# A change to a kernel

A Trainium2 kernel in raw Bass. Each change is traced through the code before it is run; then its result is given, and at the end why.

## The inputs

From the reference program:

~~~python
kernel_name = 'mk_macaron_d2_jaxref_r8_f5cf4f'
~~~

The reference program's inputs, by name, type and shape:

~~~text
L0_attn_x: float32 [16, 256, 128]
L0_attn_Wqa: float32 [128, 64]
L0_attn_Wqb: float32 [64, 128]
L0_attn_Wkva: float32 [128, 32]
L0_attn_Wkvb: float32 [32, 64]
L0_attn_Wout: float32 [128, 128]
L0_attn_bout: float32 [128]
L0_ffn_w_gate: float32 [352, 128]
L0_ffn_w_up: float32 [352, 128]
L0_ffn_w_down: float32 [128, 352]
L1_attn_Wqkv: float32 [128, 384]
L1_attn_bqkv: float32 [384]
L1_attn_Wout: float32 [128, 128]
L1_attn_bout: float32 [128]
L1_ffn_router_w: float32 [8, 128]
L1_ffn_w_gate: float32 [8, 128, 512]
L1_ffn_w_up: float32 [8, 128, 512]
L1_ffn_w_down: float32 [8, 512, 128]
~~~

## The kernel

This version passes the check below. Parts that the changes do not touch are left out, as marked.

~~~python
from contextlib import ExitStack
import numpy as np
import concourse.bass as bass
from concourse import mybir
F32 = mybir.dt.float32
BF16 = mybir.dt.bfloat16
I32 = mybir.dt.int32
ALU = mybir.AluOpType
ACT = mybir.ActivationFunctionType
AX = mybir.AxisListType
P = 128
D = 128
B, S = 16, 256
NT = B * S // P
EPS = 1e-5
I0 = 352
BLK = 16
NBX, NBH = D // BLK, I0 // BLK
HC = [(0, 128), (128, 128), (256, 96)]
EXPO, HALF = 0x7F800000, 0x00400000
MAGIC = 1.5 * 2.0 ** 22
NUDGE = 1.0 - 2.0 ** -22
H, DH = 16, 8
SL = 64
QL, KVL = 64, 32
NEG = -1e30
NE, FF = 8, 512
FC = FF // P
GT = 4
NG = NT // GT
RING = 4
NS = 72
UN = 24
TABLES = P + 2 * P + 3 * 384
NL = NS + RING
assert NS % UN == 0 and UN % RING == 0 and NS >= (2 * NT * P + NE * (P - 1)) // P
CR = 2
ROUND = 1.5 * 2.0 ** 23
def ds(start, n):
    return slice(start, start + n) if isinstance(start, int) else bass.ds(start, n)
class Chain:
    def __init__(self, eng, sem):
        self.eng, self.sem, self.base, self.n = eng, sem, 0, 0
    def did(self, ins):
        ins.then_inc(self.sem, 1)
        self.n += 1
    def settle(self):
        self.wait_ge(self.sem, self.base + self.n)
    def wait_ge(self, sem, value):
        self.eng.wait_ge(sem, value)
    def run(self, ins):
        self.did(ins)
        self.settle()
    def enter(self, i, per_pass):
        self.start = self.base + self.n
        self.base, self.n, self.per_pass = self.start + i * per_pass, 0, per_pass
    def leave(self, passes):
        assert self.n == self.per_pass, (self.n, self.per_pass)
        self.base, self.n = self.start + passes * self.per_pass, 0
def quantise(nc, ch, src, t, cols, free=None, read=None):
    c = slice(*cols)
    b = slice(cols[0] // BLK, cols[1] // BLK)
    nb = (cols[1] - cols[0]) // BLK
    blocks = src[:, c].rearrange("p (n k) -> p n k", k=BLK)
    amax, scale, inv, xn, mg = t["amax"][:, b], t["scale"][:, b], t["inv"][:, b], t["xn"][:, c], t["mg"][:, c]
    v = nc.vector
    ch.run(v.tensor_reduce(amax, blocks, AX.X, ALU.max, apply_absolute_value=True))
    if free:
        ch.wait_ge(*free)
    ch.run(v.tensor_scalar(scale, amax, 1.0 / 6.0, 1e-12, ALU.mult, ALU.max))
    ch.run(v.reciprocal(inv, scale))
    ch.run(v.tensor_scalar(inv, inv, NUDGE * 2.0 ** 22, None, ALU.mult))
    last = v.tensor_tensor(xn.rearrange("p (n k) -> p n k", k=BLK), blocks,
                           inv.unsqueeze(2).broadcast_to([P, nb, BLK]), ALU.mult)
    if read:
        last.then_inc(read[0], 1)
        ch.wait_ge(*read)
    else:
        ch.run(last)
    ch.run(v.tensor_scalar(mg.bitcast(I32), xn.bitcast(I32), 0x7FFFFFFF, None, ALU.bitwise_and))
    ch.run(v.tensor_scalar(mg, mg, MAGIC, None, ALU.max))
    return v.scalar_tensor_tensor(xn, xn, 2.0 ** -22, mg, ALU.mult, ALU.add)
def split_bias(v, ch, k):
    ch.did(v.memset(k.bias[:, :], 0.0))
    ch.run(v.tensor_copy(k.bpart[:, :], k.bload[:, :]))
    ch.did(v.tensor_copy(k.bias[0:1, :], k.bpart[0:1, :]))
    ch.run(v.tensor_tensor(k.bload[:, :], k.bload[:, :], k.bpart[:, :], ALU.subtract))
    ch.run(v.tensor_copy(k.bpart[:, :], k.bload[:, :]))
    ch.did(v.tensor_copy(k.bias[32:33, :], k.bpart[32:33, :]))
    ch.run(v.tensor_tensor(k.bload[:, :], k.bload[:, :], k.bpart[:, :], ALU.subtract))
    return v.tensor_copy(k.bias[64:65, :], k.bload[64:65, :])
QD = 6
def dequantise(nc, out, t, cols, minus, done):
    c = slice(*cols)
    b = slice(cols[0] // BLK, cols[1] // BLK)
    nb = (cols[1] - cols[0]) // BLK
    q = t["mg"][:, c]
    nc.gpsimd.tensor_tensor(q, t["xn"][:, c], t["mg"][:, c], ALU.subtract).then_inc(minus[0], 1)
    nc.gpsimd.wait_ge(*minus)
    nc.gpsimd.tensor_tensor(out[:, c].rearrange("p (n k) -> p n k", k=BLK), q.rearrange("p (n k) -> p n k", k=BLK),
                            t["scale"][:, b].unsqueeze(2).broadcast_to([P, nb, BLK]), ALU.mult).then_inc(done, 1)
class Stats:
    def __init__(self, k):
        self.k = k
        self.var = k.sem("variances_ready")
        self.std = k.sem("square_roots_ready")
        self.ready = k.sem("statistics_ready")
    def vector(self, eng, ch, phase):
        k, v = self.k, self.k.nc.vector
        me, ve, mo, vo = (k.bn[:, :, c] for c in (1, 2, 4, 5))
        ch.did(v.tensor_tensor(k.mean[:, :], me, mo, ALU.add))
        ch.did(v.tensor_tensor(k.nt[:, :], me, mo, ALU.subtract))
        ch.run(v.tensor_tensor(k.veps[:, :], ve, vo, ALU.add))
        ch.did(v.tensor_scalar(k.mean[:, :], k.mean[:, :], 0.5, None, ALU.mult))
        ch.did(v.tensor_scalar(k.veps[:, :], k.veps[:, :], 1.0 / D, EPS, ALU.mult, ALU.add))
        ch.run(v.tensor_tensor(k.nt[:, :], k.nt[:, :], k.nt[:, :], ALU.mult))
        v.scalar_tensor_tensor(k.veps[:, :], k.nt[:, :], 0.25, k.veps[:, :], ALU.mult, ALU.add).then_inc(self.var, 1)
        eng.wait_ge(self.std, phase + 1)
        ch.run(v.reciprocal(k.rstd[:, :], k.std[:, :]))
        ch.run(v.tensor_tensor(k.nt[:, :], k.rstd[:, :], k.rstd[:, :], ALU.mult))
        ch.run(v.tensor_tensor(k.nt[:, :], k.nt[:, :], k.veps[:, :], ALU.mult))
        ch.run(v.tensor_scalar(k.nt[:, :], k.nt[:, :], -0.5, 1.5, ALU.mult, ALU.add))
        ch.run(v.tensor_tensor(k.rstd[:, :], k.rstd[:, :], k.nt[:, :], ALU.mult))
        v.scalar_tensor_tensor(k.nmr[:, :], k.mean[:, :], -1.0, k.rstd[:, :], ALU.mult, ALU.mult).then_inc(self.ready, 1)
    def scalar(self, eng, phase):
        k = self.k
        eng.wait_ge(self.var, phase + 1)
        k.nc.scalar.activation(k.std[:, :], k.veps[:, :], ACT.Sqrt).then_inc(self.std, 1)
def bn_stats(k, tile):
    return k.nc.vector.bn_stats(k.bn[:, ds(tile, 1), :], k.X[:, ds(tile, 1), :])
def normalise(k, tile, out):
    return k.nc.vector.tensor_scalar(out, k.X[:, ds(tile, 1), :], k.mean[:, ds(tile, 1)],
                                     k.rstd[:, ds(tile, 1)], ALU.subtract, ALU.mult)
class Ffn:
    N = NT // 2
    XC, HC_, ALL = (0, 2 * D), (2 * D, 2 * D + 2 * I0), (0, 2 * D + 2 * I0)
    def __init__(self, k, run):
        self.k, self.run = k, run
# ... lines 139 to 153 left out
        self.s_added = k.sem("ffn_added")
    def rounds(self, eng, fn, ch=None, per=0):
        n = self.N
        fn(0, True, False, False)
        fn(1, True, False, False)
        fn(2, True, True, False)
        with eng.Fori(3, n - 1) as z:
            if ch:
                ch.enter(z - 3, per)
# ... lines 163 to 168 left out
    def cols(self, x, h):
        return self.ALL if x and h else self.XC if x else self.HC_
    def vector(self, eng, ch):
        k, v = self.k, self.k.nc.vector
        x0, q0 = self.x0, self.q0
        def fn(z, x, h, back):
            if h:
                eng.wait_ge(self.s_silu, x0 + z - 1)
                v.tensor_tensor(k.xh[:, 2 * D:].rearrange("p (a b) -> p a b", a=2), k.sg[:, :, :],
                                k.PS[:, 2:4, 0:I0], ALU.mult).then_inc(self.s_h, 1)
                eng.wait_ge(self.s_h, x0 + z - 1)
            if x:
                eng.wait_ge(self.s_xn, x0 + z + 1)
            free = (self.s_scaled, q0 + z) if not isinstance(z, int) or z or self.run else None
            quantise(k.nc, ch, k.xh, k.qt, self.cols(x, h), free,
                     (self.s_xn_read, x0 + z + 1) if x else None).then_inc(self.s_rounded, 1)
            if back:
                self.add(eng, z - 3)
        self.rounds(eng, fn, ch, QD)
        self.add(eng, self.N - 1)
    def add(self, eng, i):
        k, v = self.k, self.k.nc.vector
        eng.wait_ge(self.s_y_ps, self.x0 + i + 1)
        v.scalar_tensor_tensor(k.X[:, ds(2 * i, 2), :], k.PS[:, 7, 0:256].rearrange("p (a b) -> p a b", a=2),
                               0.5, k.X[:, ds(2 * i, 2), :], ALU.mult, ALU.add).then_inc(self.s_added, 1)
        eng.wait_ge(self.s_added, self.x0 + i + 1)
        for j in range(2):
            bn_stats(k, 2 * i + j)
    def gpsimd(self, eng, ch):
        k = self.k
        x0, q0 = self.x0, self.q0
        def fn(z, x, h, back):
            eng.wait_ge(self.s_rounded, q0 + z + 1)
            if x and (not isinstance(z, int) or z or self.run):
                eng.wait_ge(self.s_xqT_ps, x0 + z)
            if back or (h and self.run):
                eng.wait_ge(self.s_hqT_ps, x0 + z - 2)
            dequantise(k.nc, k.xhq, k.qt, self.cols(x, h), (self.s_minus, q0 + z + 1), self.s_scaled)
        self.rounds(eng, fn)
    def tensor(self, eng):
        k, t = self.k, self.k.nc.tensor
        x0, q0 = self.x0, self.q0
        def fn(z, x, h, back):
            eng.wait_ge(self.s_scaled, q0 + z + 1)
            if x:
                for j in range(2):
                    last = t.transpose(k.PS[:, 4, j * P:(j + 1) * P], k.xhq[:, j * D:(j + 1) * D], k.ident[:, :])
                last.then_inc(self.s_xqT_ps, 1)
            if h:
                for j in range(2):
                    for c, (o, w) in enumerate(HC):
                        o += 2 * D + j * I0
                        last = t.transpose(k.PS[0:w, 5 + j, c * P:(c + 1) * P], k.xhq[:, o:o + w], k.ident[:, :])
                last.then_inc(self.s_hqT_ps, 1)
            if x:
                eng.wait_ge(self.s_xqT, x0 + z + 1)
                if not isinstance(z, int) or z or self.run:
                    eng.wait_ge(self.s_h, x0 + z)
                for j in range(2):
                    for w, bank in ((0, 0), (1, 2)):
                        last = t.matmul(k.PS[:, bank + j, 0:I0], k.xqT[:, j * P:(j + 1) * P], k.wguT[:, w, :],
                                        start=True, stop=True)
                last.then_inc(self.s_gu_ps, 1)
            if h:
                eng.wait_ge(self.s_hqT, x0 + z - 1)
                if back:
                    eng.wait_ge(self.s_added, x0 + z - 2)
                for j in range(2):
                    for c, (o, w) in enumerate(HC):
                        last = t.matmul(k.PS[:, 7, j * D:(j + 1) * D], k.hqT[0:w, j, c, :], k.wdT[0:w, c, :],
                                        start=c == 0, stop=c == 2)
                last.then_inc(self.s_y_ps, 1)
        self.rounds(eng, fn)
    def scalar(self, eng):
        k, s = self.k, self.k.nc.scalar
        x0, n = self.x0, self.N
        def normalised(i):
            for j in range(2):
                ins = s.activation(k.xh[:, j * D:(j + 1) * D], k.X[:, ds(2 * i + j, 1), :].squeeze(1), ACT.Identity,
                                   bias=k.nmr[:, ds(2 * i + j, 1)], scale=k.rstd[:, ds(2 * i + j, 1)])
            ins.then_inc(self.s_xn, 1)
        eng.wait_ge(self.k.sem("statistics_ready"), self.phase + 1)
        normalised(0)
        def fn(z, x, h, back):
            if x:
                if not (isinstance(z, int) and z == n - 1):
                    eng.wait_ge(self.s_xn_read, x0 + z + 1)
                    normalised(z + 1)
                eng.wait_ge(self.s_xqT_ps, x0 + z + 1)
                if not isinstance(z, int) or z or self.run:
                    eng.wait_ge(self.s_gu_ps, x0 + z)
                s.activation(k.xqT[:, :], k.PS[:, 4, 0:256], ACT.Copy).then_inc(self.s_xqT, 1)
            if h:
                eng.wait_ge(self.s_hqT_ps, x0 + z - 1)
                if back:
                    eng.wait_ge(self.s_y_ps, x0 + z - 2)
                s.activation(k.hqT[:, :, 0:2, :].rearrange("p a b c -> p a (b c)"), k.PS[:, 5:7, 0:256], ACT.Copy)
                s.activation(k.hqT[0:96, :, 2, :], k.PS[0:96, 5:7, 256:384], ACT.Copy).then_inc(self.s_hqT, 1)
            if x:
                eng.wait_ge(self.s_gu_ps, x0 + z + 1)
                if not isinstance(z, int) or z or self.run:
                    eng.wait_ge(self.s_h, x0 + z)
                s.activation(k.sg[:, :, :], k.PS[:, 0:2, 0:I0], ACT.Silu).then_inc(self.s_silu, 1)
        self.rounds(eng, fn)
class Attention:
    def __init__(self, k, run, low_rank):
        self.k, self.low, self.run = k, low_rank, run
# ... lines 276 to 317 left out
        self.before, self.bank, self.cleared = None, 2, None
    LOW_ORDER = [(2, "split", 1), (5, "s", 7), (3, "nat", 2), (5, "pv", 2), (3, "nat", 3), (3, "nat", 4),
# ... lines 320 to 324 left out
    FULL_ORDER = [(5, "back"), (5, "norm"), (4, "s", 2), (3, "nat", 6), (3, "nat", 7), (4, "s", 3), (5, "oT"),
# ... lines 326 to 330 left out
    BUFFERED = ("xT", "proj", "s", "nat", "back")
    SMALL = ("low", "mT", "oT", "y")
    STEPS, FIRST, PASSES = B + 5, 7, 3
    def read(self, name, a, b):
        return {"s": (self.s_p, 8 * b + a + 1), "nat": (self.s_nat_read, 8 * b + a + 1),
                "back": (self.s_o, b + 1), "xT": (self.s_xnT, b + 1),
                "proj": (self.s_r, b + 1), "low": (self.s_low, b + 1), "mT": (self.s_mrow, b + 1),
                "oT": (self.s_oT, b + 1), "y": (self.s_added, b + 1)}[name]
    def users(self, t, names):
        for stage, name, *arg in self.ORDER:
            if name in names and (name != "low" or self.low):
                if not isinstance(t, int) or 0 <= t - stage - self.b0 < B:
                    yield name, arg[0] if arg else 0, t - stage
    def walk(self, eng, fn, ch=None, per=0):
        turn = 0
        def step(t, phase):
# ... lines 347 to 378 left out
    def later(b, n=1):
        return not isinstance(b, int) or b >= n
    def nat_cols(self):
        return [(S, P), (0, S)] if self.low else [(0, S), (S, S)]
    def s_cols(self):
        return [(P, 0, S), (0, P, P)] if self.low else [(0, 0, S), (S, 0, S)]
    def masks(self, transposed):
        k, two = self.k, lambda x: x.rearrange("p (b c) -> p b c", b=2)
# ... lines 387 to 401 left out
    def tensor(self, eng):
        k, t = self.k, self.k.nc.tensor
        KP = self.KP
        eng.wait_ge(self.s_pool, self.run + 1)
        def fn(name, a, b, p):
            if self.before:
                eng.wait_ge(*self.before)
            if self.cleared:
                eng.wait_ge(*self.cleared)
# ... lines 411 to 502 left out
    def scalar(self, eng):
        k, s = self.k, self.k.nc.scalar
        def fn(name, a, b, p):
            if name == "xT":
                eng.wait_ge(self.s_xnT_ps, b + 1)
                if self.later(b):
                    eng.wait_ge(self.s_low_ps if self.low else self.s_proj_ps, b)
                s.activation(k.xnT[:, :], k.PS[:, self.bank, 0:S], ACT.Copy).then_inc(self.s_xnT, 1)
            elif name == "low" and self.low:
                eng.wait_ge(self.s_low_ps, b + 1)
                if self.later(b):
                    eng.wait_ge(self.s_proj_ps, b)
                s.activation(k.low[:, :], k.PS[0:QL + KVL, 1, 0:S], ACT.Copy).then_inc(self.s_low, 1)
            elif name == "proj":
                eng.wait_ge(self.s_proj_ps, b + 1)
                if self.later(b):
                    eng.wait_ge(self.s_split_q, b)
                    eng.wait_ge(self.s_split_k, b)
                    eng.wait_ge(self.s_v, b)
                s.activation(k.r0[:, :, 0:self.W], k.PS[:, self.bank:self.bank + 2, 0:self.W],
                             ACT.Copy).then_inc(self.s_r, 1)
            elif name == "mT":
                eng.wait_ge(self.s_mT_ps, b + 1)
                if self.later(b, self.b0 + 1):
                    eng.wait_ge(self.s_mput, 64 * (b - self.b0))
                s.activation(k.mrow[:, :], k.PS[0:32, 1, 0:P].bitcast(BF16), ACT.Copy).then_inc(self.s_mrow, 1)
            elif name == "s":
                eng.wait_ge(self.s_s_ps, 8 * b + a + 1)
                if a % 2 == 0 and (a >= 4 or self.later(b)):
                    eng.wait_ge(self.s_pv, 4 * b + a // 2 - 1)
                w = S + self.NK0
                s.activation(k.pt[:, a % 4, :, 0:w], k.PS[:, self.bank:self.bank + 2, 0:w], ACT.Exp,
                             scale=self.scale).then_inc(self.s_p, 1)
            elif name == "evac":
                eng.wait_ge(self.s_pv, 4 * b + 2 * a + 2)
                if a == 0 and self.later(b):
                    eng.wait_ge(self.s_back_ps, b)
                s.activation(k.heads[:, 2 * a:2 * a + 2, :], k.PS[:, 0, :].rearrange("p (g t) -> p g t", g=2),
                             ACT.Copy).then_inc(self.s_heads, 1)
            elif name == "oT":
                eng.wait_ge(self.s_oT_ps, b + 1)
                if self.later(b):
                    eng.wait_ge(self.s_y_ps, b)
                s.activation(k.oT[:, :], k.PS[:, 1, 0:S], ACT.Copy).then_inc(self.s_oT, 1)
        self.walk(eng, fn)
    def vector(self, eng, ch):
        k, v = self.k, self.k.nc.vector
        low, n = self.low, H + self.KH
# ... lines 551 to 555 left out
        def fn(name, a, b, p):
# ... lines 557 to 593 left out
            elif name == "nat":
# ... lines 595 to 601 left out
                else:
                    out = k.m[:, :, :].rearrange("p j (u a) -> p u j a", u=2)[:, :, :, a]
                    src = two.rearrange("p u (j x) -> p u j x", j=2)
                v.tensor_reduce(out, src, AX.X, ALU.max).then_inc(self.s_nat_read, 1)
            elif name == "max":
                eng.wait_ge(self.s_nat_read, 8 * b + 8)
# ... lines 608 to 633 left out
    def gpsimd(self, eng, ch):
        k, g = self.k, self.k.nc.gpsimd
        KH, GV = self.KH, self.GV
        ks = k.ks[:, :, 0:KH * SL].rearrange("p a (h s d) -> p a h s d", s=8, d=DH)
        ch.run(g.memset(k.v[2], 0.0))
        g.memset(k.v[2][:, :, :, DH:DH + 1], 1.0).then_inc(self.s_pool, 1)
        eng.wait_ge(self.s_pool, self.run + 1)
        def copy(out, x):
            return g.tensor_tensor(out, x, k.gone[:, :].unsqueeze(2).unsqueeze(3).broadcast_to(list(x.shape)), ALU.mult)
        dk = k.dk[:, 0:2 * KH * DH].rearrange("p (a h c) -> p a h c", a=2, c=DH)
        rv = k.r0[:, :, D + KH * DH:D + (KH + GV) * DH].rearrange("p a (g c) -> p a g c", c=DH)
        if self.low:
            rk = k.r1[:, :].rearrange("p (a h c) -> p a h c", a=2, c=DH)[:, :, H:H + KH, :]
        else:
            rk = k.r0[:, :, D:2 * D].rearrange("p a (h c) -> p a h c", c=DH)
        def fn(name, a, b, p):
            if name == "split" and a == 0:
                if self.low:
                    eng.wait_ge(self.s_rope, b + 1)
                else:
                    eng.wait_ge(self.s_r, b + 1)
                if self.later(b, self.b0 + 1):
                    eng.wait_ge(self.s_kT, 32 * (b - self.b0))
                for j in range(2):
                    ch.did(copy(ks[:, j, :, 2:5, :], rk[:, j].unsqueeze(2).broadcast_to([P, KH, 3, DH])))
                ch.settle()
                ch.run(g.tensor_tensor(dk, rk, ks[:, :, :, 2, :], ALU.subtract))
                for j in range(2):
                    ch.did(copy(ks[:, j, :, 0:6:5, :], dk[:, j].unsqueeze(2).broadcast_to([P, KH, 2, DH])))
                ch.settle()
                g.tensor_tensor(ks[:, :, :, 1, :], dk, ks[:, :, :, 0, :], ALU.subtract).then_inc(self.s_split_k, 1)
            elif name == "stk" and a == 0:
                eng.wait_ge(self.s_r, b + 1)
                if self.later(b, 3):
                    eng.wait_ge(self.s_pv, 4 * (b - 2))
                copy(k.v[p][:, :, 0:GV, 0:DH], rv).then_inc(self.s_v, 1)
            elif name == "s" and not self.low:
                eng.wait_ge(self.s_p, 8 * b + a + 1)
                eng.sem_inc(self.s_seen, 1)
                e = k.pt[:, a % 4, :, :]
                g.affine_select(e[:, :, P:2 * P], e[:, :, P:2 * P], [[0, 2], [-1, P]], ALU.is_ge, 0.0, base=0,
                                channel_multiplier=1)
                g.affine_select(e[:, :, 2 * P:3 * P], e[:, :, 2 * P:3 * P], [[0, 2], [1, P]], ALU.is_ge, 0.0,
                                base=0, channel_multiplier=-1).then_inc(self.s_kept, 1)
        self.walk(eng, fn, ch, 5)
    def sync(self, sp):
        k = self.k
        def fn(name, a, b, p):
            if name == "stk":
# ... lines 683 to 688 left out
                for j in range(2):
                    sp.dma_start_transpose(dst[:, 0:n, j * P:(j + 1) * P], src[:, j, 0:n * P]).then_inc(done, 16)
            if name == "mT":
                sp.wait_ge(self.s_mrow, b + 1)
# ... lines 693 to 698 left out
class Moe:
    def __init__(self, k, name, run, last):
        self.k, self.run, self.last = k, run, last
# ... lines 702 to 734 left out
    def tensor(self, eng):
        k, t = self.k, self.k.nc.tensor
        def transposes(g):
            eng.wait_ge(self.s_xn, g + 1)
            if g >= 4:
                eng.wait_ge(self.s_xnT, g - 3)
            for j in range(GT):
                last = t.transpose(k.PS[:, g % 4, j * P:(j + 1) * P], k.xng[g][:, j, :], k.ident[:, :])
            last.then_inc(self.s_xnT_ps, 1)
# ... lines 744 to 757 left out
        t.matmul(k.PS[:, 5, 0:NT * NE], k.before[:, :], k.chosen[:, :], start=True, stop=True)
        t.matmul(k.PS[:, 6, 0:NT * NE], k.onesb[:, :], k.chosen[:, :], start=True, stop=True).then_inc(self.s_rank_ps, 1)
        for g in range(NG):
            eng.wait_ge(self.s_hot, g + 1)
# ... lines 762 to 769 left out
        def expert(n):
            return t.value_load(k.eid[0:1, ds(n, 1)], min_val=0, max_val=NE - 1)
        def xT(n, r, before, back):
            eng.wait_ge(self.s_ld[r], self.ld0 + 16 * before + 16)
            if back:
                eng.wait_ge(self.s_xT, n - 1)
            t.transpose(k.PS[:, 7 * (r % 2), 0:P], k.xs[:, r, 0:D], k.ident[:, :]).then_inc(self.s_xT_ps, 1)
        def up(n, p, w, e):
            if w == 0:
# ... lines 779 to 811 left out
    def scalar(self, eng):
        k, s = self.k, self.k.nc.scalar
        for g in range(NG):
            eng.wait_ge(self.s_xnT_ps, g + 1)
            if g >= 4:
                eng.wait_ge(self.s_lg_ps, g - 3)
            s.activation(k.xnTg[g % 4], k.PS[:, g % 4, :], ACT.Copy).then_inc(self.s_xnT, 1)
        eng.wait_ge(self.s_lg, 1)
        s.activation(k.ex[:, :, :], k.lg[:, :, :], ACT.Exp).then_inc(self.s_e, 1)
        for g in range(NG):
            eng.wait_ge(self.s_eq, g + 1)
            if g >= 2:
                eng.wait_ge(self.s_list_ps, g - 1)
            for r in range(2):
                rows = slice(r * GT, r * GT + GT)
                last = s.activation(k.hota[:, g % 2, rows, NL:2 * NL], k.eqa[:, g % 2, rows, :], ACT.Copy,
                                    scale=k.lists[:, P + NL + r:P + NL + r + 1])
            last.then_inc(self.s_part, 1)
        eng.sem_inc(self.s_silu, CR)
        eng.sem_inc(self.s_hT, CR)
        def xT(n, p, back):
            eng.wait_ge(self.s_xT_ps, n + 1)
            if back:
                eng.wait_ge(self.s_up_ps, n - 1)
            s.activation(k.xTs[:, p, :], k.PS[:, 7 * p, 0:P], ACT.Copy).then_inc(self.s_xT, 1)
        def silu(n, p):
            eng.wait_ge(self.s_gate_ps, n + 1)
            eng.wait_ge(self.s_h, n - 1 + CR)
            s.activation(k.sgs[:, p, :], k.PS[:, 1 + 2 * p, :], ACT.Silu).then_inc(self.s_silu, 1)
        xT(0, 0, False)
        xT(1, 1, False)
        silu(0, 0)
        with eng.Fori(0, NS // RING) as m:
            for u in range(RING):
                i, p = RING * m + u, u % 2
                silu(i + 1, 1 - p)
                eng.wait_ge(self.s_hT_ps, i + 1 + CR)
                eng.wait_ge(self.s_y_ps, i - 1 + CR)
                s.activation(k.hTs[:, p, :], k.PS[:, 5, :], ACT.Copy).then_inc(self.s_hT, 1)
                xT(i + 2, p, True)
        for g in range(NG):
            eng.wait_ge(self.s_ga[g % RING], self.ga0 + 16 * (g // RING) + 16)
            for j in range(GT):
                for r in range(2):
                    y, t = k.yr[:, g % RING, j, r, :], g * GT + j
                    last = s.activation(y, y, ACT.Copy, scale=k.wt[:, r, t:t + 1])
            last.then_inc(self.s_scaled, 1)
    def vector(self, eng, ch):
        k, v = self.k, self.k.nc.vector
        for s, n in ((self.s_h, CR), (self.s_y, CR)):
            eng.sem_inc(s, n)
        for g in range(NG):
            for j in range(GT):
                last = normalise(k, g * GT + j, k.xng[g][:, j, :])
            last.then_inc(self.s_xn, 1)
        eng.wait_ge(self.s_lg_ps, NG)
        ends = self.route(eng, ch)
        def hot(g, u):
            if not isinstance(g, int):
                eng.wait_ge(self.s_list_ps, g - 1)
            at, n = ds(g * GT, GT), [P, 2, GT, NL]
            hotb, eqa, tiles = (x[:, u, :, :].rearrange("p (r j) c -> p r j c", r=2) for x in (k.hotb, k.eqa, k.hota))
            iota = k.iotab[:, :].unsqueeze(1).unsqueeze(1)
            tile = k.iotab[:, ds(g * GT + 2, GT)].unsqueeze(1).unsqueeze(3).broadcast_to(n)
            v.tensor_tensor(eqa, iota[:, :, :, 0:NL].broadcast_to(n), k.qab[:, :, at].unsqueeze(3).broadcast_to(n),
                            ALU.is_equal).then_inc(self.s_eq, 1)
            v.tensor_tensor(hotb, iota.broadcast_to([P, 2, GT, P]),
                            k.qb[:, :, at].unsqueeze(3).broadcast_to([P, 2, GT, P]), ALU.is_equal)
            eng.wait_ge(self.s_eq, g + 1)
            v.tensor_tensor(tiles[:, :, :, 0:NL], eqa, tile, ALU.mult).then_inc(self.s_hot, 1)
        hot(0, 0)
        hot(1, 1)
        with eng.Fori(1, NG // 2) as m:
            for u in range(2):
                hot(2 * m + u, u)
        self.experts(eng, ch, ends)
        eng.wait_ge(self.s_list_ps, NG)
        ch.run(v.tensor_copy(k.low_part[:, :], k.PS[:, 7, NL:2 * NL]))
        ch.run(v.scalar_tensor_tensor(k.row[:, :], k.PS[:, 7, 0:NL], 2.0 * P, k.low_part[:, :], ALU.mult, ALU.add))
        ch.run(v.tensor_tensor(k.dst[:, :], k.row[:, :], k.lists[:, P:P + NL], ALU.max))
        v.tensor_scalar(k.src[:, :], k.dst[:, :], 1, None, ALU.logical_shift_right).then_inc(self.s_list, 1)
        def h(n, p):
            eng.wait_ge(self.s_silu, n + 1 + CR)
            eng.wait_ge(self.s_up_ps, n + 1)
            eng.wait_ge(self.s_hT_ps, n - 1 + CR)
            v.tensor_tensor(k.hs[:, p, :], k.sgs[:, p, :], k.PS[:, 2 + 2 * p, :], ALU.mult).then_inc(self.s_h, 1)
        def tiles(m):
            for u in range(RING):
                i, p = RING * m + u, u % 2
                h(i + 1, 1 - p)
                eng.wait_ge(self.s_y_ps, i + 1 + CR)
                if not isinstance(m, int) or self.run:
                    eng.wait_ge(self.s_st[u], self.st0 + 16 * m)
                v.tensor_copy(k.ys[:, u, :], k.PS[:, 6, 0:D]).then_inc(self.s_y, 1)
        h(0, 0)
        tiles(0)
        with eng.Fori(1, NS // RING) as m:
            tiles(m)
        for g in range(NG):
            eng.wait_ge(self.s_scaled, g + 1)
            tiles = k.X[:, g * GT:(g + 1) * GT, :]
            for r, sem in ((0, self.s_half), (1, self.s_added)):
                v.tensor_tensor(tiles, tiles, k.yr[:, g % RING, :, r, :], ALU.add).then_inc(sem, 1)
                eng.wait_ge(sem, g + 1)
            if not self.last:
                for j in range(GT):
                    bn_stats(k, g * GT + j)
    def route(self, eng, ch):
        k, v = self.k, self.k.nc.vector
        lg, ex, oh, kk = k.lg[:, :, :], k.ex[:, :, :], k.oh, k.key[:, :, :]
        def bc(x):
            return x.unsqueeze(2).broadcast_to([P, NT, NE])
# ... lines 924 to 928 left out
        src = ex
# ... lines 930 to 957 left out
        ch.run(v.tensor_scalar(nt, nt, -(0.5 - 1.0 / 256), ROUND, ALU.add, ALU.add))
        ch.run(v.tensor_scalar(nt, nt, ROUND, None, ALU.subtract))
        ch.run(v.tensor_copy(e0, nt))
        for d in (1, 2, 4):
            ch.did(v.tensor_copy(e1[:, 0:d], e0[:, 0:d]))
            ch.run(v.tensor_tensor(e1[:, d:], e0[:, d:], e0[:, 0:NE - d], ALU.add))
            e0, e1 = e1, e0
        ch.run(v.tensor_tensor(e1, e0, nt, ALU.subtract))
        ch.run(v.tensor_scalar(e1, e1, float(P), None, ALU.mult))
        s = a[:, :, :]
        ch.run(v.tensor_tensor(s, s, tot, ALU.subtract))
        ch.run(v.tensor_tensor(s, s, k.PS[:, 5, 0:NT * NE].rearrange("p (t e) -> p t e", e=NE), ALU.add))
        ch.run(v.tensor_tensor(s, s, e1.unsqueeze(1).broadcast_to([P, NT, NE]), ALU.add))
        for r in range(2):
            ch.run(v.tensor_tensor(kk, s, oh[:, r, :, :], ALU.mult))
            ch.run(v.tensor_reduce(k.top[:, r, :], kk, AX.X, ALU.add))
        ch.run(v.tensor_scalar(k.qa[:, :, :], k.top[:, :, :], 1.0 / P, -(0.5 - 1.0 / 256), ALU.mult, ALU.add))
        ch.run(v.tensor_scalar(k.qa[:, :, :], k.qa[:, :, :], ROUND, None, ALU.add))
        ch.did(v.tensor_scalar(k.qab[:, :, :], k.qa[:, :, :], ROUND, None, ALU.subtract))
        ch.run(v.tensor_scalar(k.qa[:, :, :], k.qa[:, :, :], ROUND, None, ALU.subtract))
        ch.run(v.scalar_tensor_tensor(k.qb[:, :, :], k.qa[:, :, :], -1.0 * P, k.top[:, :, :], ALU.mult, ALU.add))
        return e0
    def experts(self, eng, ch, e0):
        k, v = self.k, self.k.nc.vector
        ends = e0[0:1, :].unsqueeze(1).broadcast_to([1, NS + 2, NE])
        tile = k.tiles[0:1, :].unsqueeze(2).broadcast_to([1, NS + 2, NE])
        ch.run(v.tensor_tensor(k.cmp[0:1, :, :], tile, ends, ALU.is_ge))
        ch.run(v.tensor_reduce(k.eidf[0:1, :], k.cmp[0:1, :, :], AX.X, ALU.add))
        v.tensor_scalar(k.eid[0:1, :], k.eidf[0:1, :], NE - 1.0, None, ALU.min).then_inc(self.s_eid, 1)
    def gpsimd(self, eng, ch):
        k, g = self.k, self.k.nc.gpsimd
        for u in range(RING):
            if self.run:
                eng.wait_ge(self.s_ld[u], self.ld0)
        eng.wait_ge(k.sem("pad_rows_stored"), 32)
        eng.wait_ge(self.s_stored, 16 * NG)
        eng.wait_ge(self.s_list, 1)
        def gather(i):
            g.indirect_dma_start(k.xs[:, i % RING, :], None, k.rows[:, :],
                                 bass.IndirectOffsetOnAxis(ap=k.src[:, i:i + 1], axis=0)).then_inc(self.s_ld[i % RING], 16)
        for i in range(RING):
            gather(i)
        for i in range(NS):
            u = i % RING
            eng.wait_ge(self.s_xT_ps, i + 1)
            gather(i + RING)
            eng.wait_ge(self.s_y, i + 1 + CR)
            g.indirect_dma_start(k.outs, bass.IndirectOffsetOnAxis(ap=k.dst[:, i:i + 1], axis=0),
                                 k.ys[:, u, :], None).then_inc(self.s_st[u], 16)
    def sync(self, sp, out):
        k = self.k
# ... lines 1009 to 1015 left out
        def put(g):
            if self.last:
                sp.dma_start(out[g * GT * P:(g + 1) * GT * P, :].rearrange("(t p) d -> p t d", p=P),
                             k.X[:, g * GT:(g + 1) * GT, :]).then_inc(k.sem("stored"), 16)
# ... lines 1020 to 1033 left out
class Core:
    def __init__(self, nc, ctx):
        self.nc, self.ctx, self.sems = nc, ctx, {}
        def sb(name, shape, dt=F32):
            return ctx.enter_context(nc.sbuf_tensor(name, shape, dt))
        self.X = sb("X", [P, NT, D])
        self.bn = sb("bn", [P, NT, 6])
        self.veps, self.mean, self.std, self.rstd, self.nt, self.nmr = (
            sb(n, [P, NT]) for n in ("veps", "mean", "std", "rstd", "nt", "nmr"))
        self.gone = sb("gone", [P, 1])
        self.ident, self.identb = sb("ident", [P, P]), sb("identb", [P, P], BF16)
        self.tables = sb("tables", [P, TABLES - P], BF16)
        self.eye2 = self.tables[:, 0:2 * P].rearrange("p (e c) -> p e c", e=2)
        self.band, self.causal_n, self.causal_s = (self.tables[:, 2 * P + 384 * i:2 * P + 384 * (i + 1)] for i in range(3))
        self.bias = sb("bias", [P, 5 * D], BF16)
        self.NW = 6 * P + I0
        self.qt = {"amax": sb("q_amax", [P, 72]), "scale": sb("q_scale", [P, 72]), "inv": sb("q_inv", [P, 72]),
                   "xn": sb("q_xn", [P, self.NW]), "mg": sb("q_mg", [P, self.NW])}
        self.wraw, self.wq = sb("wraw", [P, self.NW]), sb("wq", [P, self.NW])
        self.wguT, self.wdT = sb("wguT", [P, 2, I0]), sb("wdT", [P, 3, D])
        self.xh, self.xhq = (sb(n, [P, 2 * D + 2 * I0]) for n in ("xh", "xhq"))
        self.xn, self.xqT = self.xh[:, 0:2 * D].rearrange("p (a b) -> p a b", a=2), sb("xqT", [P, 2 * P])
        self.sg = sb("sg", [P, 2, I0])
        self.hqT = sb("hqT", [P, 2, 3, P])
        self.wa, self.wb = sb("wa", [P, QL + KVL]), sb("wb", [QL + KVL, D + 96])
# ... lines 1059 to 1077 left out
        stage = self.pt[:, :, :, :].rearrange("p a b c -> p (a b c)")
        self.tload, self.bload = stage[:, 0:TABLES], stage[:, TABLES:TABLES + 5 * D]
        self.bpart = stage[:, TABLES + 5 * D:TABLES + 10 * D].bitcast(BF16)[:, 0:5 * D]
        self.heads_ = self.wraw[:, 0:1024]
        self.heads = self.heads_.rearrange("p (g t) -> p g t", g=4)
        self.o, self.oT = sb("o", [P, 2, D]), sb("oT", [P, S])
        self.rw, self.wgu = sb("rw", [P, NE]), sb("wgu", [P, 2, NE, FF])
        self.wdn = sb("wdn", [P, NE, FC, D])
        wide = [x[:, :, :].rearrange("p g t -> p (g t)").bitcast(F32) for x in self.qT + self.kT[0:2]]
        self.xng = [wide[g // 2][:, (g % 2) * GT * D:(g % 2 + 1) * GT * D].rearrange("p (j d) -> p j d", d=D)
                    for g in range(NG)]
        self.xnTg = [wide[4][:, 0:GT * P], wide[4][:, GT * P:2 * GT * P],
                     self.heads_[:, 0:GT * P], self.heads_[:, GT * P:2 * GT * P]]
        self.lg, self.ex, self.ex2 = (sb(n, [P, NT, NE]) for n in ("lg", "ex", "ex2"))
        self.key, self.oh = sb("key", [P, NT, NE]), sb("oh", [P, 2, NT, NE])
        self.chosen, self.before = sb("chosen", [P, NT * NE], BF16), sb("before", [P, P], BF16)
        self.onesb = sb("onesb", [P, P], BF16)
        self.mx, self.top, self.wt = sb("mx", [P, NT]), sb("top", [P, 2, NT]), sb("wt", [P, 2, NT])
        self.iota, self.tiles = sb("iota", [P, NE]), sb("tiles", [1, NS + 2])
        self.small, self.cmp = sb("small", [P, 3, NE]), sb("cmp", [1, NS + 2, NE])
        self.eidf, self.eid = sb("eidf", [1, NS + 2]), sb("eid", [1, NS + 2], I32)
        self.lists, self.iotab = sb("lists", [P, P + NL + 2]), sb("iotab", [P, P], BF16)
        self.qa, self.qab, self.qb = sb("qa", [P, 2, NT]), sb("qab", [P, 2, NT], BF16), sb("qb", [P, 2, NT], BF16)
        self.low_part, self.row = sb("low_part", [P, NL]), sb("row", [P, NL])
        self.dst, self.src = sb("dst", [P, NL], I32), sb("src", [P, NL], I32)
        hot = self.pt[:, 0:3].rearrange("p a b c -> p (a b c)").bitcast(BF16)
        self.hotb = hot[:, 0:2 * 2 * GT * P].rearrange("p (u i c) -> p u i c", u=2, c=P)
        self.hota = hot[:, 2 * 2 * GT * P:2 * 2 * GT * (P + 2 * NL)].rearrange("p (u i c) -> p u i c", u=2, c=2 * NL)
        self.eqa = hot[:, 2 * 2 * GT * (P + 2 * NL):2 * 2 * GT * (P + 3 * NL)].rearrange("p (u i c) -> p u i c", u=2, c=NL)
        self.xs, self.ys = sb("xs", [P, RING, D]), sb("ys", [P, RING, D])
        self.yr = self.pt[:, :, :, :].rearrange("p u a (b r d) -> p u (a b) r d", r=2, d=D)
        self.xTs = sb("xTs", [P, 2, P])
        self.sgs, self.hs, self.hTs = (self.pt[:, i, :, :] for i in range(3))
        self.rows = nc.dram_tensor("rows", ((2 + NT) * P, D), F32, kind="Internal").ap()
        self.outs = nc.dram_tensor("outs", ((2 * NT + RING) * P, D), F32, kind="Internal").ap()
        self.PS = ctx.enter_context(nc.psum_tensor("PS", [P, 8, 512], F32))
    def sem(self, name):
        if name not in self.sems:
            self.sems[name] = self.ctx.enter_context(self.nc.semaphore(name))
        return self.sems[name]
NPH = 6
def build(nc, a, out):
    with ExitStack() as ctx:
        k = Core(nc, ctx)
        s_pad = k.sem("pad_rows_stored")
        s_x, s_w, s_out = k.sem("x_loaded"), k.sem("weights_loaded"), k.sem("stored")
        s_wz, s_wq, s_wTp, s_wT = k.sem("w_zeroed"), k.sem("w_quantised"), k.sem("w_transposed"), k.sem("w_copied")
        s_w2, s_wr, s_wm = k.sem("later_weights_loaded"), k.sem("w_rounded"), k.sem("w_minus")
        s_vec, s_pool, s_masks = k.sem("vector_chain"), k.sem("pool_chain"), k.sem("masks_ready")
        s_phase, s_bz, s_bias = k.sem("phase_ended"), k.sem("bias_rows_zeroed"), k.sem("bias_split")
        kinds = [Ffn(k, 0), Attention(k, 0, True), Ffn(k, 1), Moe(k, "moe0", 0, False),
                 Attention(k, 1, False), Moe(k, "moe1", 1, True)][:NPH]
        for i, ph in enumerate(kinds):
            ph.phase = i
        stats = Stats(k)
        ENGINES = 4
        NLOAD = 24
        def ended(eng, i):
            eng.drain().then_inc(s_phase, 1)
            eng.wait_ge(s_phase, ENGINES * (i + 1))
        block = ctx.enter_context(nc.Block())
        @block.sync
        def _(sp):
            n = 0
            def load(dst, src):
                nonlocal n
                sp.dma_start(dst, src).then_inc(s_w if n < NW_FIRST else s_w2, 16)
                n += 1
            xt = a["L0_attn_x"].rearrange("(t p) d -> p t d", p=P)
            sp.dma_start(k.X[:, :, :], xt).then_inc(s_x, 16)
            sp.wait_ge(s_wz, 1)
            for w, name in enumerate(("L0_ffn_w_gate", "L0_ffn_w_up")):
                for c, (o, m) in enumerate(HC):
                    load(k.wraw[0:m, (3 * w + c) * P:(3 * w + c + 1) * P], a[name][o:o + m, :])
            load(k.wraw[:, 6 * P:6 * P + I0], a["L0_ffn_w_down"])
            load(k.ident[:, :], a["ident"])
            load(k.tload[:, :], a["tables"])
            assert n == NW_FIRST, n
            load(k.wa[:, 0:QL], a["L0_attn_Wqa"])
            load(k.wa[:, QL:QL + KVL], a["L0_attn_Wkva"])
            load(k.wb[0:QL, 0:D], a["L0_attn_Wqb"])
            load(k.wb[QL:QL + KVL, D:D + 96], a["wkvb"])
            load(k.wout0[:, :], a["L0_attn_Wout"])
            sp.wait_ge(s_bz, 1)
            for r in range(0, 3 * 32, 32):
                load(k.bload[r:r + 1, 0:3 * D], a["L1_attn_bqkv"])
                load(k.bload[r:r + 1, 3 * D:4 * D], a["L0_attn_bout"])
                load(k.bload[r:r + 1, 4 * D:5 * D], a["L1_attn_bout"])
            load(k.cos[:, :, :], a["cos"])
            load(k.sin[:, :, :], a["sin"])
            load(k.wqkv[:, :], a["L1_attn_Wqkv"])
            load(k.wout1[:, :], a["L1_attn_Wout"])
            load(k.rw[:, :], a["router_t"])
            load(k.iota[:, :], a["iota"])
            load(k.tiles[:, :], a["tiles"])
            load(k.lists[:, :], a["lists"])
            load(k.wgu[:, 0], a["L1_ffn_w_gate"].rearrange("e d f -> d e f"))
            load(k.wgu[:, 1], a["L1_ffn_w_up"].rearrange("e d f -> d e f"))
            for e in range(NE):
                load(k.wdn[:, e], a["L1_ffn_w_down"][e].rearrange("(c p) d -> p c d", p=P))
            assert n == NW_FIRST + NW_LOADS, n
            sp.wait_ge(s_w, 16 * NW_FIRST)
            for i in range(2):
                sp.dma_start(k.rows[i * P:(i + 1) * P, :], k.ident[:, :]).then_inc(s_pad, 16)
            sp.wait_ge(s_w2, 16 * NW_LOADS)
            for ph in kinds:
                if isinstance(ph, Attention):
                    ph.sync(sp)
                if isinstance(ph, Moe):
                    ph.sync(sp, out)
            sp.wait_ge(s_phase, ENGINES * NPH)
            sp.wait_ge(s_out, 16 * NG)
        @block.gpsimd
        def _(pool):
            nc.gpsimd.memset(k.wraw[:, :], 0.0).then_inc(s_wz, 1)
            nc.gpsimd.memset(k.bload[:, :], 0.0).then_inc(s_bz, 1)
            ch = Chain(pool, s_pool)
            stacks = [x[:, :, :].bitcast(F32) for x in (k.ks, k.qs)]
            for x in stacks + [k.vt[:, :, :, :]]:
                ch.did(nc.gpsimd.memset(x, 0.0))
            ch.did(nc.gpsimd.memset(k.gone[:, :], 1.0))
            ch.settle()
            for j in range(2):
                ch.did(nc.gpsimd.memset(k.ks[:, j, :].rearrange("p (h s d) -> p h s d", s=8, d=DH)[:, :, 6, 0:2], 1.0))
            ch.run(nc.gpsimd.memset(k.vt[:, :, :, DH:DH + 1], 1.0))
            pool.wait_ge(s_wr, 1)
            dequantise(nc, k.wq, k.qt, (0, k.NW), (s_wm, 1), s_wq)
            for i, ph in enumerate(kinds):
                ph.gpsimd(pool, ch)
                ended(pool, i)
        @block.vector
        def _(dve):
            ch = Chain(dve, s_vec)
            dve.wait_ge(s_x, 16)
            with dve.Fori(0, NT // 8) as m:
                for j in range(8):
                    bn_stats(k, 8 * m + j)
            dve.wait_ge(s_w, 16 * NW_FIRST)
            quantise(nc, ch, k.wraw, k.qt, (0, k.NW)).then_inc(s_wr, 1)
            ch.did(nc.vector.tensor_copy(k.identb[:, :], k.ident[:, :]))
            ch.did(nc.vector.tensor_scalar(k.before[:, :], k.tload[:, 0:P], 0.0, None, ALU.is_lt))
            ch.did(nc.vector.memset(k.onesb[:, :], 1.0))
            nc.vector.tensor_copy(k.tables[:, :], k.tload[:, P:]).then_inc(s_masks, 1)
            dve.wait_ge(s_wTp, 1)
            for w in range(2):
                for c, (o, m) in enumerate(HC):
                    ch.did(nc.vector.tensor_copy(k.wguT[:, w, o:o + m], k.PS[:, w, c * P:c * P + m]))
            for c, (o, m) in enumerate(HC):
                last = nc.vector.tensor_copy(k.wdT[0:m, c, :], k.PS[0:m, 2, c * P:(c + 1) * P])
            last.then_inc(s_wT, 1)
            for i, ph in enumerate(kinds):
                if i == 1:
                    dve.wait_ge(s_w2, 16 * NW_LOADS)
                    ch.did(nc.vector.tensor_copy(k.iotab[:, :], k.lists[:, 0:P]))
                    split_bias(nc.vector, ch, k).then_inc(s_bias, 1)
                stats.vector(dve, ch, i)
                ph.vector(dve, ch)
                ended(dve, i)
        @block.scalar
        def _(act):
            for i, ph in enumerate(kinds):
                stats.scalar(act, i)
                ph.scalar(act)
                ended(act, i)
        @block.tensor
        def _(pe):
            pe.wait_ge(s_w, 16 * NW_FIRST)
            pe.wait_ge(s_wq, 1)
            for w in range(2):
                for c in range(3):
                    nc.tensor.transpose(k.PS[:, w, c * P:(c + 1) * P], k.wq[:, (3 * w + c) * P:(3 * w + c + 1) * P],
                                        k.ident[:, :])
            for c, (o, m) in enumerate(HC):
                last = nc.tensor.transpose(k.PS[0:m, 2, c * P:(c + 1) * P], k.wq[:, 6 * P + o:6 * P + o + m], k.ident[:, :])
            last.then_inc(s_wTp, 1)
            pe.wait_ge(s_wT, 1)
            for i, ph in enumerate(kinds):
                if i == 1:
                    pe.wait_ge(s_masks, 1)
                    pe.wait_ge(s_bias, 1)
                    pe.wait_ge(s_w2, 16 * NW_LOADS)
                ph.tensor(pe)
                ended(pe, i)
NW_FIRST = 6 + 1 + 2
NW_LOADS = 7 + 9 + 2 + 6 + NE
_SHAPE = (B, S, D)
def kernel(**inputs):
    import numpy as _np
    import concourse.bacc as _bacc
    from concourse import mybir as _mybir
    from concourse.bass_utils import run_bass_kernel_spmd as _run
    nc = _bacc.Bacc("TRN2", target_bir_lowering=False, num_devices=1)
    arrays = {n: _np.ascontiguousarray(x) for n, x in inputs.items()}
    arrays["L0_attn_x"] = arrays["L0_attn_x"].reshape(-1, D)
    for n in ("L0_attn_bout", "L1_attn_bqkv", "L1_attn_bout"):
        arrays[n] = arrays[n].reshape(1, -1)
    kvb = arrays.pop("L0_attn_Wkvb")
    kvb = kvb.reshape(KVL, 4, DH, 2)
    wk = _np.repeat(kvb[..., 0], 2, axis=1).reshape(KVL, -1)
    arrays["wkvb"] = _np.ascontiguousarray(_np.concatenate([wk, kvb[..., 1].reshape(KVL, -1)], 1))
    arrays["router_t"] = _np.ascontiguousarray(arrays.pop("L1_ffn_router_w").T)
    f = _np.float32
    arrays["ident"] = _np.eye(P, dtype=f)
    up, low = _np.triu(_np.full((P, P), NEG, f), 1), _np.tril(_np.full((P, P), NEG, f), -1)
    eye, h = arrays["ident"], P // 2
    halves = [[eye[0:h], eye[h:P], up[0:h], low[0:h, 0:h], up[h:P, h:P], low[h:P],
               up[0:h], up[0:h], up[h:P, h:P], up[h:P, h:P],
               low[0:h, 0:h], low[0:h, 0:h], low[h:P], low[h:P]]] * 2
    arrays["tables"] = _np.concatenate([up, _np.concatenate([_np.concatenate(x, 1) for x in halves], 0)], 1)
    arrays["iota"] = _np.tile(_np.arange(NE, dtype=f), (P, 1))
    p, c = _np.arange(P)[:, None], _np.arange(NL)[None, :]
    arrays["lists"] = _np.concatenate([_np.tile(_np.arange(P), (P, 1)), P * (c % RING) + p, 2 * p, 2 * p + 1], 1).astype(f)
    arrays["tiles"] = _np.arange(NS + 2, dtype=f).reshape(1, -1)
    inv = (f(1.0) / _np.power(f(10000.0), _np.arange(0, DH, 2, dtype=f) / f(DH))).astype(f)
    ang = _np.outer(_np.arange(S, dtype=f), inv).astype(f)
    for n, fn in (("cos", _np.cos), ("sin", _np.sin)):
        tab = _np.repeat(fn(ang).astype(f), 2, axis=1)
        arrays[n] = _np.ascontiguousarray(tab.reshape(2, P, DH).transpose(1, 0, 2))
    args = {n: nc.dram_tensor(f"in_{n}", x.shape, _mybir.dt.from_np(x.dtype), kind="ExternalInput").ap()
            for n, x in arrays.items()}
    out = nc.dram_tensor("out_0", (B * S, D), _mybir.dt.float32, kind="ExternalOutput").ap()
    build(nc, args, out)
    r = _run(nc, [{f"in_{n}": x for n, x in arrays.items()}], core_ids=[0])
    return _np.asarray(r.results[0]["out_0"]).reshape(_SHAPE)
~~~

## The check

Each version is built for the chip and then run in the instruction-level simulator with its race detector on. The run must end, and the outputs must be finite and agree with the reference within bounds. A version can fail by a data race, a semaphore race, a deadlock, NaN or inf, wrong values, a read of memory that it has not written, or a refusal by the build. The simulator fills memory that was never written with NaN and refuses most reads of bytes that still belong to an earlier tile. The race detector takes semaphore waits and drains, with what follows from them, as order. Queue order serves between TensorE's matmuls and transposes, except in the row-tile case below; on another engine it does not order a compute instruction's write after an earlier compute instruction's read, whatever the distance. It also counts as data races, when nothing orders them, two engines on one PSUM bank and 32-partition quadrant, reads included; two matmuls from different row tiles of one tiling mode into one bank and quadrant; and two Pool instructions in which different Q7 cores both read or both write the same 16 partitions, the cores being counted from each operand's start partition. A wait on an engine's compute instruction covers its earlier compute instructions. Most reads of SBUF or PSUM bytes last written under another tensor's name are refused, padding included.

## Change 1, to the kernel above

~~~diff
--- before.py
+++ after.py
@@ -1120,6 +1120,7 @@
     with ExitStack() as ctx:
         k = Core(nc, ctx)
         s_pad = k.sem("pad_rows_stored")
+        s_x2, s_b, s_tables = k.sem("second_half_of_x_loaded"), k.sem("biases_loaded"), k.sem("tables_loaded")
         s_x, s_w, s_out = k.sem("x_loaded"), k.sem("weights_loaded"), k.sem("stored")
         s_wz, s_wq, s_wTp, s_wT = k.sem("w_zeroed"), k.sem("w_quantised"), k.sem("w_transposed"), k.sem("w_copied")
         s_w2, s_wr, s_wm = k.sem("later_weights_loaded"), k.sem("w_rounded"), k.sem("w_minus")
@@ -1143,26 +1144,30 @@
                 nonlocal n
                 sp.dma_start(dst, src).then_inc(s_w if n < NW_FIRST else s_w2, 16)
                 n += 1
+            def bias(dst, src):
+                sp.dma_start(dst, src).then_inc(s_b, 16)
             xt = a["L0_attn_x"].rearrange("(t p) d -> p t d", p=P)
-            sp.dma_start(k.X[:, :, :], xt).then_inc(s_x, 16)
             sp.wait_ge(s_wz, 1)
             for w, name in enumerate(("L0_ffn_w_gate", "L0_ffn_w_up")):
                 for c, (o, m) in enumerate(HC):
                     load(k.wraw[0:m, (3 * w + c) * P:(3 * w + c + 1) * P], a[name][o:o + m, :])
             load(k.wraw[:, 6 * P:6 * P + I0], a["L0_ffn_w_down"])
             load(k.ident[:, :], a["ident"])
-            load(k.tload[:, :], a["tables"])
             assert n == NW_FIRST, n
+            for i, sem in enumerate((s_x, s_x2)):
+                half = slice(i * NT // 2, (i + 1) * NT // 2)
+                sp.dma_start(k.X[:, half, :], xt[:, half, :]).then_inc(sem, 16)
+            sp.wait_ge(s_bz, 1)
+            for r in range(0, 3 * 32, 32):
+                bias(k.bload[r:r + 1, 0:3 * D], a["L1_attn_bqkv"])
+                bias(k.bload[r:r + 1, 3 * D:4 * D], a["L0_attn_bout"])
+                bias(k.bload[r:r + 1, 4 * D:5 * D], a["L1_attn_bout"])
+            sp.dma_start(k.tload[:, :], a["tables"]).then_inc(s_tables, 16)
             load(k.wa[:, 0:QL], a["L0_attn_Wqa"])
             load(k.wa[:, QL:QL + KVL], a["L0_attn_Wkva"])
             load(k.wb[0:QL, 0:D], a["L0_attn_Wqb"])
             load(k.wb[QL:QL + KVL, D:D + 96], a["wkvb"])
             load(k.wout0[:, :], a["L0_attn_Wout"])
-            sp.wait_ge(s_bz, 1)
-            for r in range(0, 3 * 32, 32):
-                load(k.bload[r:r + 1, 0:3 * D], a["L1_attn_bqkv"])
-                load(k.bload[r:r + 1, 3 * D:4 * D], a["L0_attn_bout"])
-                load(k.bload[r:r + 1, 4 * D:5 * D], a["L1_attn_bout"])
             load(k.cos[:, :, :], a["cos"])
             load(k.sin[:, :, :], a["sin"])
             load(k.wqkv[:, :], a["L1_attn_Wqkv"])
@@ -1202,39 +1207,42 @@
             ch.run(nc.gpsimd.memset(k.vt[:, :, :, DH:DH + 1], 1.0))
             pool.wait_ge(s_wr, 1)
             dequantise(nc, k.wq, k.qt, (0, k.NW), (s_wm, 1), s_wq)
+            pool.wait_ge(s_b, 16 * 9)
+            split_bias(nc.gpsimd, ch, k).then_inc(s_bias, 1)
             for i, ph in enumerate(kinds):
                 ph.gpsimd(pool, ch)
+                if i == 0:
+                    pool.wait_ge(s_tables, 16)
+                    ch.did(nc.gpsimd.tensor_scalar(k.before[:, :], k.tload[:, 0:P], 0.0, None, ALU.is_lt))
+                    ch.did(nc.gpsimd.memset(k.onesb[:, :], 1.0))
+                    nc.gpsimd.tensor_copy(k.tables[:, :], k.tload[:, P:]).then_inc(s_masks, 1)
                 ended(pool, i)
         @block.vector
         def _(dve):
             ch = Chain(dve, s_vec)
-            dve.wait_ge(s_x, 16)
-            with dve.Fori(0, NT // 8) as m:
-                for j in range(8):
-                    bn_stats(k, 8 * m + j)
             dve.wait_ge(s_w, 16 * NW_FIRST)
             quantise(nc, ch, k.wraw, k.qt, (0, k.NW)).then_inc(s_wr, 1)
-            ch.did(nc.vector.tensor_copy(k.identb[:, :], k.ident[:, :]))
-            ch.did(nc.vector.tensor_scalar(k.before[:, :], k.tload[:, 0:P], 0.0, None, ALU.is_lt))
-            ch.did(nc.vector.memset(k.onesb[:, :], 1.0))
-            nc.vector.tensor_copy(k.tables[:, :], k.tload[:, P:]).then_inc(s_masks, 1)
-            dve.wait_ge(s_wTp, 1)
-            for w in range(2):
-                for c, (o, m) in enumerate(HC):
-                    ch.did(nc.vector.tensor_copy(k.wguT[:, w, o:o + m], k.PS[:, w, c * P:c * P + m]))
-            for c, (o, m) in enumerate(HC):
-                last = nc.vector.tensor_copy(k.wdT[0:m, c, :], k.PS[0:m, 2, c * P:(c + 1) * P])
-            last.then_inc(s_wT, 1)
+            for i, sem in enumerate((s_x, s_x2)):
+                dve.wait_ge(sem, 16)
+                with dve.Fori(i * NT // 16, (i + 1) * NT // 16) as m:
+                    for j in range(8):
+                        bn_stats(k, 8 * m + j)
+            ch.run(nc.vector.tensor_copy(k.identb[:, :], k.ident[:, :]))
             for i, ph in enumerate(kinds):
                 if i == 1:
                     dve.wait_ge(s_w2, 16 * NW_LOADS)
-                    ch.did(nc.vector.tensor_copy(k.iotab[:, :], k.lists[:, 0:P]))
-                    split_bias(nc.vector, ch, k).then_inc(s_bias, 1)
+                    nc.vector.tensor_copy(k.iotab[:, :], k.lists[:, 0:P])
                 stats.vector(dve, ch, i)
                 ph.vector(dve, ch)
                 ended(dve, i)
         @block.scalar
         def _(act):
+            act.wait_ge(s_wTp, 1)
+            for w in range(2):
+                nc.scalar.activation(k.wguT[:, w, :], k.PS[:, w, 0:I0], ACT.Copy)
+            nc.scalar.activation(k.wdT[:, 0:2, :], k.PS[:, 2, 0:2 * P].rearrange("p (c d) -> p c d", c=2), ACT.Copy)
+            o, m = HC[2]
+            nc.scalar.activation(k.wdT[0:m, 2, :], k.PS[0:m, 2, 2 * P:3 * P], ACT.Copy).then_inc(s_wT, 1)
             for i, ph in enumerate(kinds):
                 stats.scalar(act, i)
                 ph.scalar(act)
@@ -1258,8 +1266,8 @@
                     pe.wait_ge(s_w2, 16 * NW_LOADS)
                 ph.tensor(pe)
                 ended(pe, i)
-NW_FIRST = 6 + 1 + 2
-NW_LOADS = 7 + 9 + 2 + 6 + NE
+NW_FIRST = 6 + 1 + 1
+NW_LOADS = 7 + 2 + 6 + NE
 _SHAPE = (B, S, D)
 def kernel(**inputs):
     import numpy as _np
~~~

### Trace

1. The hunks, in order.
- H1: new semaphores `s_x2`, `s_b`, `s_tables`.
- H2: the load of `X` moves behind the eight `s_w` loads and splits into halves on `s_x` and `s_x2`. The nine bias loads move up and count on `s_b`. `tload` counts on `s_tables`.
- H3, Pool: `split_bias` runs on `nc.gpsimd` after the weight `dequantise` (`bias`, `bpart`, `bload`, `s_bias`). After phase 0 Pool writes `before`, `onesb` and `tables` and increments `s_masks`.
- H3, Vector: `quantise` comes first, then `bn_stats` in two loops, then the `identb` copy as `ch.run`. The PSUM copies and the waits on `s_wTp` are gone. The `iotab` copy loses its increment.
- H3, Scalar: four Copy activations move PS banks 0, 1, 2 into `wguT` and `wdT`, waiting on `s_wTp` and incrementing `s_wT`.
- H4: `NW_FIRST` = 8, `NW_LOADS` = 15 + 8 = 23.

2. Load counts. First group: 6 + `w_down` + `ident` = 8, which matches. Later group: wa twice, wb twice, wout0 (5), cos, sin (7), wqkv, wout1 (9), rw, iota, tiles, lists (13), wgu twice (15), wdn 8 (23), which matches. Every wait is for a full count: `s_w` 128, `s_b` 144, `s_tables` 16, `s_x` 16, `s_x2` 16, `s_w2` 368. No partial count can meet any of them.

3. Deadlock at start-up? Sync waits on `s_wz` and `s_bz`, the first two Pool memsets. Vector waits on `s_w`, then gives `s_wr`. Pool gives `s_wq`, then waits on `s_b`, which depends only on `s_bz`. PE gives `s_wTp`, Scalar gives `s_wT`. No cycle forms. `s_masks` is given before Pool's `ended(pool, 0)`, and PE waits for it at i == 1.

4. `bn_stats` loops. NT = 32. For i = 0, `Fori(0, 2)` covers tiles 0 to 15 after `s_x`. For i = 1, `Fori(2, 4)` covers tiles 16 to 31 after `s_x2`, the second half of the load. All 32 tiles are covered. Does the read of `k.bn` in `stats.vector` follow these writes? `ch.run(...tensor_copy(k.identb...))` waits on an instruction issued after them, and the check counts a wait on an engine's compute instruction as covering its earlier compute instructions. `ident` is read after `s_w`. Scalar reads `X` after `statistics_ready`, which follows both waits.

5. Scalar copies, gate and up. The transposes write bank w, columns c·128 to (c+1)·128, so 0 to 383 on all 128 partitions. The old copies took offsets (0,128), (128,128), (256,96), where c·P equals o, so they form the contiguous range 0:352. The new read `PS[:, w, 0:I0]` gives the same bytes.

6. Scalar copies, down. Bank 2 holds c = 0 and 1 on 128 partitions at columns 0:256, and c = 2 on partitions 0:96 at columns 256:384. The reads are `PS[:, 2, 0:256]` into `wdT[:, 0:2, :]` and `PS[0:96, 2, 256:384]`, so nothing unwritten is read. ScalarE may read PSUM, and the dtype is fp32 on both sides. `s_wT` sits on the last copy and covers the earlier three. PE waits on `s_wT` before its phase 0 matmuls into banks 0 to 3. Vector first reads banks 2:4 after `s_silu`, which Scalar issues after these copies, so no two engines meet on a bank.

7. `tload` lifetime. `tload`, `bload` and `bpart` are disjoint column ranges of `pt`: 0:1536, 1536:2176 and 2176 onward. Pool reads `tload` after `s_tables` and before its drain in `ended(pool, 0)`. The printed Ffn code does not touch `pt`. Attention's Scalar writes into `pt` come after `ended(act, 0)`, which needs Pool's drain. The three late Pool instructions write `before`, `onesb` and `tables`, all from partition 0 over 128 partitions, so each core keeps its own 16.

8. Pool chain count. The two `ch.did` after phase 0 raise `ch.n` by 2 with no settle. The next `ch.run` waits for `base + n`, which includes them. The increments come from one engine and the count stays exact. `Ffn.gpsimd` does not use `ch`.

9. `iotab` without an increment. It is written at i == 1 after `s_w2`. The following `ch.run` calls and the drain in `ended(dve, 1)` cover it long before Moe's `hot` reads it.

10. `split_bias` on Pool, instruction by instruction, with cores counted from each operand's start partition as the check states.
- a: `memset(bias[:, :])`, did. Core k writes partitions 16k to 16k+15.
- b: `tensor_copy(bpart, bload)`, run. The settle covers a and b.
- c: `tensor_copy(bias[0:1], bpart[0:1])`, did. Core 0 reads partition 0 of `bpart`.
- d: `tensor_tensor(bload, bload, bpart)`, run. Core 0 reads partitions 0 to 15 of `bpart`. The same core reads in c and d, so this pair is clean.
- e: `tensor_copy(bpart, bload)`, run, after the settle of d.
- f: `ch.did(v.tensor_copy(k.bias[32:33, :], k.bpart[32:33, :]))`. The operands start at partition 32, so by the check's counting core 0 reads `bpart` partition 32 and writes `bias` partition 32.
- g: `ch.run(v.tensor_tensor(k.bload[:, :], k.bload[:, :], k.bpart[:, :], ALU.subtract))`. The operands start at 0, so core 2 reads `bpart` partitions 32 to 47.

11. Is there an order between f and g? `did` only attaches an increment. `run` issues g first and waits afterwards, so no wait lies between the two. The Trainium skill, GPSIMD Engine Reference, warns that consecutive Pool instructions are no barrier between the Q7 cores, since each core starts the next instruction once its own share is done. The check counts as a race two Pool instructions in which different cores both read the same 16 partitions. Here core 0 in f and core 2 in g both read partitions 32 to 47, both from `bpart`. On VectorE this was a read beside a read and needed nothing. On Pool it meets the rule on every run.

12. The rest of `split_bias`. The final copy `bias[64:65]` from `bload[64:65]` follows the settle of g, so it is ordered. Its successor in `Ffn.gpsimd` waits on `s_rounded`, which does not depend on it. That `dequantise` reads `xn` and `mg` from partition 0, where core 4 serves partitions 64 to 79, while the copy used core 0 there on other tensors. Whether the rule goes by partition group across tensors is not stated, and f against g comes earlier in any case.

13. Legality on Pool. No PSUM operand appears. The operands are fp32 and bf16 in SBUF, with start partitions 0, 32 and 64. Whether the build accepts `is_lt` in a Pool `tensor_scalar`, or a `tensor_tensor` of fp32 with bf16, the Trainium skill does not say. A refusal would precede the run, but nothing printed supports one.

14. Left out: `__init__`, `masks`, `walk` and parts of Attention's `tensor` and `vector`. The users of `bias` and `identb` lie there, and the finding does not rest on them.

15. Weighing. Counts, shapes and cross-engine waits close in steps 2 to 9. The pair f and g in step 11 is fixed by program text and does not depend on the schedule, and it is met before phase 0 work on Pool. A build refusal from step 13 is possible but unsupported. The forecast is a data race between two Pool instructions on `bpart` partitions 32 to 47.

Verdict before the run: it fails with a data race (chance of passing: 13 in 100).

### Result

The version failed with a data race.

~~~text
RaceCondition: Serialization hazard (Pool instruction with Q7 core 0 reading SBUF partitions 32-47 then Pool instruction with Q7 core 2 reading SBUF partitions 32-47): the earlier instruction is Pool instruction #22 and engine Pool is only synchronized with Pool instructions through #21 when the current instruction issues; two Q7 cores both reading, or both writing, the same 16 SBUF partitions at the same time can corrupt data and hang the Pool engine (seen on trn2 hardware). Make the Pool engine wait for the earlier instruction's completion before it issues the current one.
Earlier instruction:
I-601 :  PL TensorCopy wait:S[pool_chain]>=12 out=[dt.bfloat16@bias_set+20480:[[640, 1], [1, 640]]] in=[dt.bfloat16@pt_set+266496:[[8192, 1], [1, 640]]]  update:S[pool_chain]++1
Current instruction:
I-602 :  PL TensorTensor out=[dt.float32@pt_set+1536:[[4096, 128], [1, 640]]] in=[dt.float32@pt_set+1536:[[4096, 128], [1, 640]], dt.bfloat16@pt_set+4352:[[8192, 128], [1, 640]]] op=AluOpType.subtract  update:S[pool_chain]++1
~~~

## Trying a fix

Step 11 found it: #22 (I-601) is the copy into `bias[32:33]`, core 0; I-602 is the full subtraction, core 2; both read partitions 32-47. Each needs a completion wait between. Step 12's `bias[64:65]` copy has the same slip and gets a wait on `s_bias`.

~~~diff
--- before.py
+++ after.py
@@ -87,5 +87,5 @@
     ch.run(v.tensor_tensor(k.bload[:, :], k.bload[:, :], k.bpart[:, :], ALU.subtract))
     ch.run(v.tensor_copy(k.bpart[:, :], k.bload[:, :]))
-    ch.did(v.tensor_copy(k.bias[32:33, :], k.bpart[32:33, :]))
+    ch.run(v.tensor_copy(k.bias[32:33, :], k.bpart[32:33, :]))
     ch.run(v.tensor_tensor(k.bload[:, :], k.bload[:, :], k.bpart[:, :], ALU.subtract))
     return v.tensor_copy(k.bias[64:65, :], k.bload[64:65, :])
@@ -1210,4 +1210,5 @@
             pool.wait_ge(s_b, 16 * 9)
             split_bias(nc.gpsimd, ch, k).then_inc(s_bias, 1)
+            pool.wait_ge(s_bias, 1)
             for i, ph in enumerate(kinds):
                 ph.gpsimd(pool, ch)
~~~

`run` raises `pool_chain` to 13 and waits for it before the subtraction. The `s_bias` wait places the copy from partition 64, on core 0, before phase 0's `dequantise`, where core 4 reads partitions 64-79. No increment is added, so counts stay exact, and both waits rest on issued Pool work, so no cycle forms. The main risk is a later fault, in the moved mask writes or in left-out lines, which this one hid. Chance of passing: 87 in 100.

The patched version passed the check.

The run confirms the cure: with `run` on the `bias[32:33]` copy, the check finds no race, and no later fault appears; the patched version was not run on a chip. No run cured the first race without the `s_bias` wait, so its need rests on the core counting. The patch gives up the overlap of the `bias[32:33]` copy with the subtraction and of the `bias[64:65]` copy with phase 0's first `dequantise`. The whole change stays.

## Why change 1 failed

The deciding rule is in the check and the message: two Q7 cores must not both read, or both write, the same 16 partitions unordered, and the cores are counted from each operand's start partition.

Before the change these lines ran on VectorE, where the pair only shared a read of `bpart`.

The message says this can corrupt data and hang Pool on trn2 hardware. The Trainium skill, GPSIMD Engine Reference, confirms that consecutive Pool instructions are no barrier.

The trace in hindsight. The forecast was right, and steps 10 and 11 decided it. The doubt of step 13 is settled for the build: it accepted the Pool operands, since the failing run reached the race and the patched version passed. The doubt of step 12, about the `bias[64:65]` copy against the next `dequantise`, is not settled by a run: the patched version adds `pool.wait_ge(s_bias, 1)` there, and no run went without it once the first race was cured. Step 7 rested partly on left-out Ffn lines for "does not touch `pt`", and step 4 on the check's covering rule for `k.bn`.

To carry over. When code moves from VectorE to Pool, check every two Pool instructions with no completion wait between them, neighbours or not, whose operands start at different partitions. If different Q7 cores then both read or both write the same 16 partitions, a Pool wait that covers the earlier one, or a Pool drain, must come before the later one, even where both only read.
